# A change to a kernel

A Trainium2 kernel in raw Bass. Each change is traced through the code before it is run; then its result is given, and at the end why.

## The inputs

The reference program's inputs, by name, type and shape:

~~~text
x: float32 [16, 128, 128]
ctx_1024: float32 [16, 128, 128]
fside_BxS2_0: float32 [16, 128]
itok_BxS2_0_7: int32 [16, 128]
mask_BxS2_bf0: bool [16, 128]
L0_attn_w_qkv: float32 [128, 384]
L0_attn_w_out: float32 [128, 128]
L0_xattn_Wq: float32 [128, 128]
L0_xattn_Wk_b: float32 [8, 128, 128]
L0_xattn_Wv_b: float32 [8, 128, 128]
L0_xattn_Wo: float32 [128, 128]
L0_xattn_bo: float32 [128]
L0_ffn_in_proj_w: float32 [384, 128]
L0_ffn_in_proj_b: float32 [384]
L0_ffn_out_proj_w: float32 [128, 128]
L0_ffn_out_proj_b: float32 [128]
L0_ffn_ln1_g: float32 [128]
L0_ffn_ln1_b: float32 [128]
L0_ffn_ln2_g: float32 [128]
L0_ffn_ln2_b: float32 [128]
L0_ffn_wg: float32 [128, 8]
L0_ffn_w1: float32 [8, 128, 512]
L0_ffn_b1: float32 [8, 512]
L0_ffn_w2: float32 [8, 512, 128]
L0_ffn_b2: float32 [8, 128]
~~~

## The kernel

This version passes the check below. Parts that the changes do not touch are left out, as marked.

~~~python
import numpy as np
import concourse.bass as bass
from concourse import mybir
from contextlib import ExitStack
B, S, D = 16, 128, 128
H, HD = 16, 8
NBUCKET = 8
MH, MHD = 4, 32
E, FF = 8, 512
CAP = B * S // E
EPS = 1e-5
MASKED = float(2 ** 100)
QUADS = 4
T = 2 * B
PERIODS = range(-3, T + 6)
# ... lines 16 to 32 stand in the diff
    nloads = [0]
    NPOS = S // B
    st = ExitStack()
    with st:
        def sb(name, shape, dt=f32):
            return st.enter_context(nc.sbuf_tensor(name, shape, dt))
# ... lines 39 to 42 left out
        wq_sb = sb("wq_sb", [128, D])
        wkv_sb = sb("wkv_sb", [128, NBUCKET, 2 * D])
# ... lines 45 to 50 left out
        wg_sb = sb("wg_sb", [128, E])
# ... lines 52 to 55 left out
        ident = sb("ident", [128, 128])
        causal = sb("causal", [128, 2, QUADS, 128], bf16)
        ident_bf = sb("ident_bf", [128, 128], bf16)
        samepos = sb("samepos", [128, 128], bf16)
        before = sb("before", [128, 128], bf16)
        ones_bf = sb("ones_bf", [128, 128], bf16)
        rank = sb("rank", [128, B, E])
# ... lines 63 to 72 stand in the diff
        padT_words = sb("padT_words", [128, B // 4], mybir.dt.int32)
        negpadT = sb("negpadT", [128, B])
        y1T = sb("y1T", [128, B, S])
# ... lines 76 to 82 stand in the diff
        veps = sb("veps", [128, 1])
        minus_half = sb("minus_half", [128, 1])
# ... lines 85 to 92 stand in the diff
        negsel = sb("negsel", [128, QUADS, S], f32r)
        p_sb = sb("p_sb", [128, 2, QUADS, QUADS, S])
        m_sb = sb("m_sb", [128, 2, QUADS, QUADS])
        pT = sb("pT", [128, 2, QUADS, QUADS, S])
        oT = sb("oT", [128, 2, 2 * S])
        rden = sb("rden", [128, H])
        o_sb = sb("o_sb", [128, 2, D])
        ofT = sb("ofT", [128, S])
        loop_room = p_sb[:, :, :, :, :].rearrange("p u j r k -> p (u j r k)")
# ... lines 102 to 119 stand in the diff
        ve16 = sb("ve16", [128, B])
        half16 = sb("half16", [128, B])
        rs16 = sb("rs16", [128, B])
        spare = wkv_sb[:, :, :].rearrange("p e n -> p (e n)")
# ... lines 124 to 133 left out
        kept = over_wkv(B * E, E)
        keptT = over_wkv(128)
        crep = over_wkv(D)
        b1w2 = over_wkv(E * D, D)
# ... lines 138 to 156 stand in the diff
            f_sum f_drec f_divided f_pT_done f_pT_copied f_pv_done aT_ready f_proj_done z_ready w_ready y1_ready
            y1T_done y1T_copied logits_done route_step shifted gexp_ready pick_ready gate_ready place_done
# ... lines 159 to 164 stand in the diff
            return v.unsqueeze(2).broadcast_to([128, B, E])
        def group(g):
            return slice(32 * g, 32 * g + 32)
        def v_slots(t):
# ... lines 169 to 188 stand in the diff
            sp.dma_start(padT_words[:, :], padT).then_inc(s["times_in"], 16)
            sp.dma_start(wq_sb[:, :], wq).then_inc(s["xw_in"], 16)
            sp.dma_start(w_out_sb[:, 1, :], wo).then_inc(s["xw_in"], 16)
            sp.dma_start(bo_rows[:, :], bo.partition_broadcast(128)).then_inc(s["xw_in"], 16)
            loads = [(w1t_sb[:, :, :, :], w1t.rearrange("e (c p) d -> p e c d", p=128)),
                     (w2_sb[:, :, :, :], w2.rearrange("e (c p) d -> p e c d", p=128)),
# ... lines 195 to 209 stand in the diff
                  .then_inc(s["stored"], 16)
# ... lines 211 to 216 stand in the diff
            dve.memset(m_pad[:, :], 0.0).then_inc(s["ones_ready"], 1)
            dve.memset(vaug, 0.0).then_inc(s["ones_ready"], 1)
# ... lines 219 to 222 left out
            dve.wait_ge(s["consts_in"], 48)
# ... lines 224 to 245 left out
            def norm_rows(t):
# ... lines 247 to 249 left out
                dve.tensor_scalar(xn[:, :], x_sb[:, t % B, :], mv[:, 0:1], rstd[:, :],
                                  ALU.subtract, ALU.mult).then_inc(s["xn_ready"], 1)
            def spread(dst, rows):
                return dve.tensor_tensor(dst, rows.unsqueeze(1).broadcast_to([128, QUADS, S]),
                                         heads[:, 0, :].unsqueeze(2).broadcast_to([128, QUADS, S]), ALU.mult)
# ... lines 255 to 264 stand in the diff
                spread(kTm[:, t % 2, :, :], keysT(t)).then_inc(s["kTm_ready"], 1)
            def queries_by_head(t):
                dve.wait_ge(s["qk_copied"], t + 1)
                if t >= 2:
                    for g in range(QUADS):
                        dve.wait_ge(sT_done[g], t - 1)
                spread(qTm[:, t % 2, :, :], qk_sb[:, t % 2, 0, :]).then_inc(s["qTm_ready"], 1)
# ... lines 272 to 281 left out
            def divide(t):
# ... lines 283 to 288 left out
                dve.tensor_tensor(o_sb[:, t % 2, :].rearrange("p (h d) -> p h d", d=HD), o16[:, :, 0:HD],
                                  rden[:, :].unsqueeze(2).broadcast_to([128, H, HD]),
                                  ALU.mult).then_inc(s["o_ready"], 1)
            def residual(t):
                if t >= B:
                    dve.wait_ge(s["bo_added"], t - B + 1)
# ... lines 295 to 308 stand in the diff
                                  ALU.mult, ALU.add).then_inc(s["negpad_ready"], 1)
                dve.tensor_scalar(negpadT[:, :], padT_words[:, :].bitcast(mybir.dt.uint8), MASKED, -MASKED,
                                  ALU.mult, ALU.add).then_inc(s["negpad_ready"], 1)
                dve.wait_ge(s["negpad_ready"], 2)
            def cross_masks(b):
                dve.scalar_tensor_tensor(xmask[:, b, :], tk[:, b, :], tq[:, b:b + 1], negpad[:, b, :],
                                         ALU.is_le, ALU.mult).then_inc(s["xmask_ready"], 1)
                dve.tensor_scalar(xmaskT[:, b, :], tk[:, b, :], tq[:, b:b + 1], negpadT[:, b:b + 1],
                                  ALU.is_ge, ALU.mult).then_inc(s["xmaskT_ready"], 1)
# ... lines 318 to 330 left out
            for p in PERIODS:
# ... lines 332 to 358 left out
                    y0_rows(p - Y0_ROWS)
                if p == B - 4:
# ... lines 361 to 371 stand in the diff
                    cross_masks(p - 3)
                if live(p + 1):
                    maxima(p + 1)
            for i in range(4):
                dve.wait_ge(s["qk_done"], 2 * i + 2)
                if i % 2 == 0:
                    dve.wait_ge(s["kblk_zeroed"], i // 2 + 1)
                for j in range(MH - 1):
                    rows = slice(MHD * j, MHD * (j + 1))
# ... lines 381 to 474 left out
        def _(pool):
            pool.wait_ge(s["ones_ready"], 8)
            def norm_power(t):
                pool.wait_ge(s["veps_ready"], t + 1)
                if t >= 1:
# ... lines 480 to 498 stand in the diff
                    pool.wait_ge(s["xw_in"], 48)
                pool.wait_ge(s["xn_ready"], t + 1)
                rows = x_sb[:, t % B, :]
                pool.tensor_tensor(rows, rows, bo_rows[:, :], ALU.add).then_inc(s["bo_added"], 1)
# ... lines 503 to 506 left out
            for p in PERIODS:
                if live(p + 3):
# ... lines 509 to 527 stand in the diff
            pool.wait_ge(s["y0_ready"], B)
            pool.tensor_tensor(x_sb[:, :, :], x_sb[:, :, :], ln_rows[:, 3, :].unsqueeze(1).broadcast_to([128, B, D]),
                               ALU.add).then_inc(s["xb_ready"], 1)
            pool.wait_ge(s["f_xT_done"], B)
            pool.tensor_tensor(y0, y0, ob_rows[:, :].unsqueeze(1).broadcast_to([128, B, D]), ALU.add)\
# ... lines 533 to 552 left out
        def _(act):
# ... lines 554 to 569 left out
            def exp_group(t, g):
# ... lines 571 to 573 left out
                act.activation(pT[:, t % 2, g, :, :], quad[4 + g], ACT.Exp).then_inc(s["exped"], 1)
            def copy_heads(t):
# ... lines 576 to 578 left out
                act.copy(oT[:, t % 2, :], bank[4][:, 0:2 * S]).then_inc(s["oT_copied"], 1)
            def copy_qk(t):
                act.wait_ge(s["qkv_done"], t + 1)
# ... lines 582 to 592 stand in the diff
                if t >= 3:
# ... lines 594 to 608 stand in the diff
            for p in PERIODS:
                if live(p):
                    turn_max(p)
                if live(p + 2):
# ... lines 613 to 618 stand in the diff
                if live(p - 1):
                    copy_heads(p - 1)
                if live(p + 2):
# ... lines 622 to 629 stand in the diff
                    y0T_copy(p - Y0_TURN)
            act.wait_ge(s["ffn_w_in"], 16 * nloads[0])
            act.wait_ge(s["w_ffq_ready"], 2)
            for i in range(4):
# ... lines 634 to 636 left out
                rows = slice(MHD * (MH - 1), MHD * MH)
# ... lines 638 to 644 left out
            for m in range(B + 4):
                if m < B:
                    act.wait_ge(s["f_least_ready"], m + 1)
                    for r in range(QUADS):
                        ins = act.activation(p_sb[:, (m // 4) % 2, m % 4, r, :], quad[m % 4][:, r, :], ACT.Exp,
# ... lines 650 to 665 left out
            for b in range(B):
                act.wait_ge(s["y1T_done"], b + 1)
                act.copy(y1T[:, b, :], bank[4 + b % 2][:, 0:128]).then_inc(s["y1T_copied"], 1)
                if b in (1, 9):
                    half = b // 9
# ... lines 671 to 682 left out
        def _(pe):
# ... lines 684 to 696 left out
            def turn_o(t):
# ... lines 698 to 700 left out
                for i in range(2):
                    mm = pe.transpose(bank[3][:, S * i:S * (i + 1)], oT[:, t % 2, S * i:S * (i + 1)], ident[:, :])
# ... lines 703 to 714 left out
            def scores_by_key(t):
                pe.wait_ge(s["qTm_ready"], t + 1)
                if t >= 1:
                    pe.wait_ge(s["exped"], 4 * t)
                if t >= 2:
# ... lines 720 to 728 stand in the diff
                    pe.wait_ge(s["f_xT_copied"], t - Y0_TURN)
                if t >= B:
                    pe.wait_ge(s["xmaskT_ready"], t - B + 1)
# ... lines 732 to 741 left out
            def less_max(t):
                pe.wait_ge(s["mT_copied"], t + 1)
                for j in range(QUADS):
                    for g in range(QUADS):
                        mm = pe.matmul(quad[4 + g][:, j, :], negsel[group(g), j, :], mT[group(g), :],
# ... lines 747 to 749 left out
            def scores_by_query(t):
                pe.wait_ge(s["kTm_ready"], t + 1)
                if t == 0:
                    pe.wait_ge(s["consts_in"], 48)
                if t >= B:
                    pe.wait_ge(s["xmask_ready"], t - B + 1)
                for g in (0, 1, 3, 2):
                    if g == 0 and t >= 1:
# ... lines 758 to 763 stand in the diff
                        pe.wait_ge(s["resid_done"], t - 3)
                    if t >= B:
                        pe.matmul(quad[g], ident_bf[:, :],
                                  xmask[:, t - B, :].unsqueeze(1).broadcast_to([128, QUADS, S]),
                                  start=True, stop=False, skip_group_check=True)
# ... lines 769 to 774 left out
            def weighted_sum(t):
# ... lines 776 to 780 left out
                for i in range(2):
                    for w in range(2):
                        for c in range(QUADS):
                            h = 8 * i + 2 * c + w
                            mm = pe.matmul(quad[4][32 * c:32 * c + 32, i, :], vaug[:, t % 3, h, :],
                                           pT[:, t % 2, h // 4, h % 4, :], start=(w == 0), stop=(w == 1),
                                           skip_group_check=True)
                mm.then_inc(s["pv_done"], 1)
            def project_qkv(t):
                pe.wait_ge(s["xnT_copied"], t + 1)
                if t >= 2:
                    pe.wait_ge(s["exped"], 4 * (t - 2) + 2)
                elif t == 1:
                    pe.wait_ge(s["qk_copied"], 1)
# ... lines 795 to 797 left out
                if t < B:
                    for a in range(2):
# ... lines 800 to 806 stand in the diff
                if t == 0:
                    pe.wait_ge(s["attn_w_in"], 16)
                if t == B:
# ... lines 810 to 827 stand in the diff
                else:
                    pe.wait_ge(s["m_copied"], i)
                pe.wait_ge(s["exped"], min(4 * p + 4, 4 * T))
                for e in range(2 * i, 2 * i + 2):
                    for c in range(FC):
                        mm = pe.matmul(quad[7][:, e % 2, :], w1t_sb[:, e, c, :], w2_sb[:, e, c, :],
                                       start=(c == 0), stop=(c == FC - 1))
                mm.then_inc(s["m_done"], 1)
            def y0T_turn(b, p):
                pe.wait_ge(s["y0_ready"], b + 1)
                pe.wait_ge(s["exped"], min(4 * p + 3, 4 * T))
                if b >= 1:
                    pe.wait_ge(s["f_xT_copied"], b)
                pe.transpose(bank[6][:, 0:128], y0[:, b, :], ident[:, :]).then_inc(s["f_xT_done"], 1)
            for p in PERIODS:
                if live(p):
# ... lines 844 to 849 stand in the diff
                    turn_heads(p - 3)
# ... lines 851 to 858 left out
                if live(p - 1):
# ... lines 860 to 867 stand in the diff
                    y0T_turn(p - Y0_TURN, p)
# ... lines 869 to 871 left out
            pe.wait_ge(s["oT_copied"], T)
            pe.wait_ge(s["resid_done"], T)
            pe.wait_ge(s["o_ready"], T)
            pe.wait_ge(s["mT_copied"], T)
            pe.wait_ge(s["exped"], 4 * T)
            for i in range(4):
# ... lines 878 to 884 left out
                for g in range(4 * i, 4 * i + 4):
                    mm = pe.matmul(quad[4 + i][:, g % 4, :], y0T[:, g, :], inw_sb[:, 2 * D:3 * D],
# ... lines 887 to 892 left out
            for m in range(B + 4):
                if m < B:
# ... lines 895 to 898 left out
                    pe.matmul(quad[m % 4], qT[:, m, :], kblk(slice(0, 128), m, 1)[:, 0], start=False, stop=True,
                              skip_group_check=True).then_inc(s["f_s_done"], 1)
                n = m - 3
                if 0 <= n < B:
# ... lines 903 to 905 left out
                    for r in range(QUADS):
                        mm = pe.transpose(quad[4 + n % 2][:, r, :], p_sb[:, (n // 4) % 2, n % 4, r, :], ident[:, :])
                    mm.then_inc(s["f_pT_done"], 1)
                n = m - 4
                if n >= 0:
# ... lines 911 to 914 left out
                    for j in range(MH):
                        mm = pe.matmul(quad[6 + i % 2][MHD * j:MHD * (j + 1), n % 4, :],
# ... lines 917 to 954 left out
            for k in range(1, B):
                mm = pe.matmul(bank[7][:, k * E:B * E], ones_bf[:, :], picks[:, 0:(B - k) * E],
# ... lines 957 to 963 left out
            for m in range(B + 1):
                if m < B:
                    if m >= 2:
                        pe.wait_ge(s["gated"], m - 1)
                    for e in range(E):
                        row = m * E + e
                        mm = pe.matmul(quad[2 * (m % 2) + e // 4][:, e % 4, :],
# ... lines 971 to 983 left out
def kernel(**inputs):
# ... lines 985 to 988 left out
    a = {k: _np.asarray(v) for k, v in inputs.items()}
    import ml_dtypes
    bf = ml_dtypes.bfloat16
# ... lines 992 to 1001 stand in the diff
        "w_out": a["L0_attn_w_out"],
        "wq": a["L0_xattn_Wq"],
        "wkv": _np.concatenate([a["L0_xattn_Wk_b"], a["L0_xattn_Wv_b"]], axis=2),
        "wo": a["L0_xattn_Wo"],
# ... lines 1006 to 1023 left out
        "c_causal": _np.stack([_np.stack([_np.where(flip * (32 * c + p[:, None] % 32 - p) >= 0, 0.0, -MASKED)
                                          for c in range(4)], axis=1) for flip in (1, -1)], axis=1).astype(bf),
        "c_samepos": _np.where(p[:, None] % 8 == p[None, :] % 8, 0.0, MASKED).astype(bf),
        "c_before": (p[:, None] < p[None, :]).astype(bf),
# ... lines 1028 to 1033 stand in the diff
    arrays = {k: _np.ascontiguousarray(v) for k, v in arrays.items()}
    nc = _bacc.Bacc("TRN2", target_bir_lowering=False, num_devices=1)
# ... lines 1036 to 1041 stand in the diff
~~~

## The check

Each version is built for the chip and then run in the instruction-level simulator with its race detector on. The run must end, and the outputs must be finite and agree with the reference within bounds. A version can fail by a data race, a semaphore race, a deadlock, NaN or inf, wrong values, a read of memory that it has not written, or a refusal by the build. The simulator fills memory that was never written with NaN and refuses most reads of bytes that still belong to an earlier tile.

## Change 1, to the kernel above

~~~diff
--- before.py
+++ after.py
@@ -16,17 +16,18 @@
 Y0_STATS, Y0_ROWS, Y0_TURN = 20, 21, 22
 def live(t):
     return 0 <= t < T
-def kv_halves(p):
-    if p < 3:
-        return []
-    double = range(4, 15, 2)
-    first = p - 3 + sum(d < p for d in double)
-    return [n for n in range(first, first + 1 + (p in double)) if n < 2 * B]
-KV_PERIOD = {n: p for p in PERIODS for n in kv_halves(p)}
-def decoder_kernel(nc, x, ctxT, fside, fsideT, itok, pad, padT, w_qkv, w_out, wq, wkv, wo, bo,
+SORT_TILES = 23
+SORT_GROUP = 3
+SORT_GROUPS = 8
+SORT_FROM = 5
+def sort_group(p):
+    return p - SORT_FROM if 0 <= p - SORT_FROM < SORT_GROUPS else None
+def tiles_of(i):
+    return range(SORT_GROUP * i, min(SORT_GROUP * (i + 1), SORT_TILES))
+def decoder_kernel(nc, x, ctx, fside, fsideT, itokT, pad, padT, w_qkv, w_out, wq, wkv, wo, bo,
                    inw, inb, ow, ob, g1, be1, g2, be2, wg, w1t, b1t, w2, b2,
                    c_ident, c_ident_bf, c_heads, c_causal, c_samepos, c_before, c_rank,
-                   c_batchof, c_pick_expert, out):
+                   c_batchof, c_pick_expert, c_sort, ctx_sorted, kv_sorted, out):
     f32, f32r, bf16 = mybir.dt.float32, mybir.dt.float32r, mybir.dt.bfloat16
     ALU, ACT, AX = mybir.AluOpType, mybir.ActivationFunctionType, mybir.AxisListType
     FC = FF // 128
@@ -63,10 +64,13 @@
         batchof = sb("batchof", [128, B])
         heads = sb("heads", [128, 2, QUADS])
         x_sb = sb("x_sb", [128, B, D])
-        ctx_sb = sb("ctx_sb", [128, B, S])
-        itok_i = sb("itok_i", [128, B, S], mybir.dt.int32)
-        itok_bf = sb("itok_bf", [128, B, S], bf16)
-        onehot = sb("onehot", [128, B, NBUCKET, S], bf16)
+        ctx_sb = sb("ctx_sb", [128, B, D])
+        y0 = sb("y0", [128, B, D])[:, :, :]
+        room = sb("room", [128, 4 * B * S])
+        itokT_i = sb("itokT_i", [128, B], mybir.dt.int32)
+        sort_c = sb("sort_c", [128, 112])
+        slot_i = sb("slot_i", [128, B], mybir.dt.int32)
+        tile_bucket = sb("tile_bucket", [128, 24], mybir.dt.int32)
         tk = sb("tk", [128, B, S])
         tq = sb("tq", [128, B])
         pad_words = sb("pad_words", [128, B, S // 4], mybir.dt.int32)
@@ -76,7 +80,7 @@
         both_masks = y1T[:, :, :].rearrange("p b s -> p (b s)").bitcast(bf16)\
             .rearrange("p (a b s) -> p a b s", a=2, b=B)
         xmask, xmaskT = both_masks[:, 0], both_masks[:, 1]
-        negpad = itok_i[:, :, :].rearrange("p b s -> p (b s)").bitcast(bf16)[:, 0:B * S]\
+        negpad = y0[:, :, :].rearrange("p b s -> p (b s)").bitcast(bf16)[:, 0:B * S]\
             .rearrange("p (b s) -> p b s", b=B)
         stats = sb("stats", [128, 6])
         mv = sb("mv", [128, 2])
@@ -85,8 +89,8 @@
         rstd = sb("rstd", [128, 1])
         xn = sb("xn", [128, D])
         xnT = sb("xnT", [128, S])
-        cm = sb("cm", [128, 2, NBUCKET, S])
-        kv_sb = sb("kv_sb", [128, 2, B, D])
+        kv_sb = sb("kv_sb", [128, B, 2 * D])
+        mexp = sb("mexp", [128, E, D])
         qk_sb = sb("qk_sb", [128, 2, 2, S])
         m_pad = sb("m_pad", [128, 128])
         mT = sb("mT", [128, S], f32r)
@@ -102,18 +106,33 @@
         kTm, qTm = (loop_room[:, 1024 * i:1024 * (i + 1)].rearrange("p (u j k) -> p u j k", u=2, j=QUADS)
                     for i in range(2))
         vaug = loop_room[:, 2048:3584].rearrange("p (u h c) -> p u h c", u=3, h=H)
-        free = onehot[:, :, :, :].rearrange("p b e s -> p (b e s)").bitcast(f32)
-        spans = [free[:, i * B * S:(i + 1) * B * S].rearrange("p (b s) -> p b s", b=B) for i in range(4)]
+        spans = [room[:, i * B * S:(i + 1) * B * S].rearrange("p (b s) -> p b s", b=B) for i in range(4)]
         y0T, qT, z16, aT = spans
-        y0 = itok_i[:, :, :].bitcast(f32)
+        srt = room[:, 0:3072].rearrange("p (t d) -> p t d", d=D)
+        kv_stage = room[:, 3072:4608].rearrange("p (u t n) -> p u t n", u=2, t=SORT_GROUP)
+        srtT = room[:, 4608:4992].rearrange("p (t k) -> p t k", k=S)
+        zeros = room[:, 4992:5120]
+        counted = room[:, 5120:5256]
+        hotT = room[:, 5256:5320].bitcast(bf16).rearrange("p (b e) -> p b e", e=NBUCKET)
+        bucket_sums = room[:, 5320:5324].bitcast(bf16)
+        itok_f = room[:, 5324:5340]
+        over = room[:, 5340:5468].rearrange("p (e i) -> p e i", e=NBUCKET)
+        ntiles, first, beyond = (room[:, 5468 + 8 * i:5476 + 8 * i] for i in range(3))
+        earlier = room[:, 5492:5556].rearrange("p (e f) -> p e f", e=NBUCKET)
+        spot = room[:, 5556:5684].rearrange("p (b e) -> p b e", e=NBUCKET)
+        slot_f = room[:, 5684:5700]
+        passed = room[:, 5700:5892].rearrange("p (t e) -> p t e", e=NBUCKET)
+        bucket_f = room[:, 5892:5916]
+        bucket_no = sort_c[:, 0:8]
+        steps_of_128 = sort_c[:, 8:24]
+        before_e = sort_c[:, 24:88].rearrange("p (e f) -> p e f", e=NBUCKET)
+        tile_no = sort_c[:, 88:112]
         y1 = tk[:, :, :]
         vM = ctx_sb[:, :, :]
         prod = pT[:, :, :, :, :].rearrange("p u j r q -> p u (j r q)")[:, :, 0:E * D]\
             .rearrange("p u (e d) -> p u e d", e=E)
-        mexp = cm[:, 0, :, :]
         cblk = p_sb[:, 0, :, :, :].rearrange("p j r k -> p (j r) k")
-        pick_expert = itok_bf[0:E, :, :].rearrange("p b s -> p (b s)").bitcast(f32)\
-            .rearrange("p (e r) -> p e r", e=E)
+        pick_expert = sb("pick_expert", [E, E, 128])
         pick_all = sb("pick_all", [E, 128])
         st16 = sb("st16", [128, B, 6])
         mv16 = sb("mv16", [128, B, 2])
@@ -138,19 +157,20 @@
         keptT_bf = sb("keptT_bf", [128, 128], bf16)
         pick_bf = sb("pick_bf", [128, B, E], bf16)
         def kblk(rows, g, n):
-            half = (kv_sb[rows, :, :, :].rearrange("p a b c -> p (a b c)"),
+            half = (kv_sb[rows, :, :].rearrange("p b n -> p (b n)"),
                     w1t_sb[rows, :, :, :].rearrange("p a b c -> p (a b c)"))[g // 8]\
                 .rearrange("p (g j s) -> p g j s", g=B // 2, j=MH)
             return half[:, g % 8:g % 8 + n]
         ps = st.enter_context(nc.psum_tensor("ps", [128, 8, 512], f32))
         bank = [ps[:, i, :] for i in range(8)]
         quad = [b.rearrange("p (r k) -> p r k", r=QUADS) for b in bank]
-        names = """ident_in consts_in itok_in wkv_in times_in x_in x_rest_in wqkv_in attn_w_in ctx_in xw_in
+        names = """ident_in consts_in sort_in zeros_ready zero_rows sort_step counting counts_done counts_copied slots_ready
+            buckets_ready scattered sorted_in sorted_rest_in wkv_even wkv_odd srtT_done srtT_copied kvs_done kvs_copied kvs_even_stored
+            kvs_odd_stored kv_in_0 kv_in_1 kv_in_2 kv_in_3 kv_in_4 kv_in_5 kv_in_6 kv_in_7 times_in x_in x_rest_in wqkv_in attn_w_in ctx_in xw_in
             ffn_w_in ones_ready wq_ready w_ffq_ready bn_step veps_ready pow_done xn_ready xT_done xnT_copied
             qkv_done qk_copied v_copied v_placed kTm_ready qTm_ready s_low s_high max_low max_high mT_done
             mT_copied sT_0 sT_1 sT_2 sT_3 exped pv_done oT_copied oTT_done den_done o_ready fT_done
-            fT_copied proj_done resid_done bo_added itok_ready onehot_step negpad_ready xmask_ready
-            xmaskT_ready cm_ready kv_done kv_copied
+            fT_copied proj_done resid_done bo_added negpad_ready xmask_ready xmaskT_ready
             stored m_done m_copied cb_done b1w2_ready crep_done
             crep_copied st_step mv_step ve_ready rs_ready y0_ready y0_biased f_xT_done f_xT_copied
             qk_done qT_ready kblk_zeroed k_ready k_last_ready v_done v_ready f_s_done f_least_ready f_exped
@@ -159,6 +179,9 @@
             kept_ready keptT_done keptT_copied cblk_ready xb_ready hot_done gated ffn_done out_rows""".split()
         assert len(names) == len(set(names))
         s = {n: sem(n) for n in names}
+        wkv_in = [s["wkv_even"], s["wkv_odd"]]
+        kvs_stored = [s["kvs_even_stored"], s["kvs_odd_stored"]]
+        kv_in = [s[f"kv_in_{i}"] for i in range(B // 2)]
         sT_done = [s["sT_0"], s["sT_1"], s["sT_2"], s["sT_3"]]
         block = st.enter_context(nc.Block())
         def bcast(v):
@@ -169,20 +192,24 @@
             pairs = vaug[:, t % 3, :, :].rearrange("p h c -> p (h c)").rearrange("p (m c) -> p m c", c=64)
             return bass.AP(pairs.tensor, pairs.offset, [list(pairs.ap[0]), [64, H // 2], [48, 2], [1, HD]])
         def keysT(t):
-            return kv_sb[:, 0, t - B, :] if t >= B else qk_sb[:, t % 2, 1, :]
+            return qk_sb[:, t % 2, 1, :]
         @block.sync
         def _(sp):
             sp.dma_start(x_sb[:, 0:4, :], x[0:4].rearrange("b s d -> s b d")).then_inc(s["x_in"], 16)
             sp.dma_start(w_qkv_sb[:, :], w_qkv).then_inc(s["wqkv_in"], 16)
             sp.dma_start(ident[:, :], c_ident).then_inc(s["ident_in"], 16)
             sp.dma_start(heads[:, :, :], c_heads).then_inc(s["consts_in"], 16)
+            sp.dma_start(itokT_i[:, :], itokT).then_inc(s["sort_in"], 16)
+            sp.dma_start(sort_c[:, :], c_sort).then_inc(s["sort_in"], 16)
+            sp.dma_start(before[:, :], c_before).then_inc(s["sort_in"], 16)
             sp.dma_start(causal[:, :, :, :], c_causal).then_inc(s["consts_in"], 16)
             sp.dma_start(ident_bf[:, :], c_ident_bf).then_inc(s["consts_in"], 16)
             sp.dma_start(x_sb[:, 4:B, :], x[4:B].rearrange("b s d -> s b d")).then_inc(s["x_rest_in"], 16)
             sp.dma_start(w_out_sb[:, 0, :], w_out).then_inc(s["attn_w_in"], 16)
-            sp.dma_start(itok_i[:, :, :], itok.partition_broadcast(128)).then_inc(s["itok_in"], 16)
-            sp.dma_start(ctx_sb[:, :, :], ctxT.rearrange("b d s -> d b s")).then_inc(s["ctx_in"], 16)
-            sp.dma_start(wkv_sb[:, :, :], wkv.rearrange("e d n -> d e n")).then_inc(s["wkv_in"], 16)
+            sp.dma_start(ctx_sb[:, :, :], ctx.rearrange("b s d -> s b d")).then_inc(s["ctx_in"], 16)
+            sp.wait_ge(s["zeros_ready"], 1)
+            sp.dma_start(ctx_sorted.rearrange("(t p) d -> p t d", p=128),
+                         zeros.unsqueeze(1).broadcast_to([128, 24, D])).then_inc(s["zero_rows"], 16)
             sp.dma_start(tk[:, :, :], fside.partition_broadcast(128)).then_inc(s["times_in"], 16)
             sp.dma_start(tq[:, :], fsideT).then_inc(s["times_in"], 16)
             sp.dma_start(pad_words[:, :, :], pad.partition_broadcast(128)).then_inc(s["times_in"], 16)
@@ -195,15 +222,33 @@
                      (b1t_sb[:, :, :], b1t.rearrange("(c p) e -> p c e", p=128)), (b2_sb[:, :], b2),
                      (inw_sb[:, :], inw), (inb_col[:, :], inb), (ow_sb[:, :], ow),
                      (ob_rows[:, :], ob.partition_broadcast(128)),
-                     (wg_sb[:, :], wg), (samepos[:, :], c_samepos), (before[:, :], c_before),
+                     (wg_sb[:, :], wg), (samepos[:, :], c_samepos),
                      (rank[:, :, :], c_rank), (batchof[:, :], c_batchof),
                      (pick_all[:, :], c_pick_expert[:, E, :])]
             loads += [(ln_rows[:, i, :], v.partition_broadcast(128)) for i, v in enumerate((g1, be1, g2, be2))]
             for dst, src in loads:
                 sp.dma_start(dst, src).then_inc(s["ffn_w_in"], 16)
-            sp.wait_ge(s["onehot_step"], 4 * NBUCKET)
-            sp.dma_start(pick_expert, c_pick_expert[:, 0:E, :]).then_inc(s["ffn_w_in"], 16)
+            sp.dma_start(pick_expert[:, :, :], c_pick_expert[:, 0:E, :]).then_inc(s["ffn_w_in"], 16)
             nloads[0] = len(loads) + 1
+            def bucket_weights(i):
+                for t in tiles_of(i):
+                    e = sp.value_load(tile_bucket[0:1, t:t + 1], min_val=0, max_val=NBUCKET - 1)
+                    sp.dma_start(wkv_sb[:, t % 8, :], wkv[bass.ds(e, 1), :, :].rearrange("o d n -> d (o n)"))\
+                      .then_inc(wkv_in[i % 2], 16)
+            sp.wait_ge(s["buckets_ready"], 1)
+            bucket_weights(0)
+            bucket_weights(1)
+            sp.wait_ge(s["scattered"], 16 * B)
+            rows = ctx_sorted[0:128 * SORT_TILES].rearrange("(t p) d -> p t d", p=128)
+            sp.dma_start(srt[:, 0:6, :], rows[:, 0:6]).then_inc(s["sorted_in"], 16)
+            sp.dma_start(srt[:, 6:SORT_TILES, :], rows[:, 6:]).then_inc(s["sorted_rest_in"], 16)
+            for i in range(SORT_GROUPS):
+                n = len(tiles_of(i))
+                sp.wait_ge(s["kvs_copied"], 2 * i + n - 1)
+                rows = kv_sorted[384 * i:384 * i + 128 * n].rearrange("(t p) n -> p t n", p=128)
+                sp.dma_start(rows, kv_stage[:, i % 2, 0:n, :]).then_inc(kvs_stored[i % 2], 16)
+                if i + 2 < SORT_GROUPS:
+                    bucket_weights(i + 2)
             for i in range(B // 2):
                 sp.wait_ge(s["out_rows"], 2 * i + 2)
                 sp.dma_start(out[2 * i:2 * i + 2].rearrange("b s d -> s b d"), y0[:, 2 * i:2 * i + 2, :])\
@@ -211,6 +256,7 @@
             sp.wait_ge(s["stored"], 16 * (B // 2))
         @block.vector
         def _(dve):
+            dve.memset(zeros, 0.0).then_inc(s["zeros_ready"], 1)
             dve.memset(minus_half[:, :], -0.5).then_inc(s["ones_ready"], 1)
             dve.memset(half16[:, :], -0.5).then_inc(s["ones_ready"], 1)
             dve.memset(ones_bf[:, :], 1.0).then_inc(s["ones_ready"], 1)
@@ -255,10 +301,7 @@
             def keys_by_head(t):
                 if t == 0:
                     dve.wait_ge(s["consts_in"], 48)
-                if t < B:
-                    dve.wait_ge(s["qk_copied"], t + 1)
-                else:
-                    dve.wait_ge(s["kv_copied"], 2 * (t - B) + 1)
+                dve.wait_ge(s["qk_copied"], t + 1)
                 if t >= 2:
                     dve.wait_ge(s["s_low"], 2 * t - 2)
                     dve.wait_ge(s["s_high"], 2 * t - 2)
@@ -295,14 +338,43 @@
                 dve.wait_ge(s["proj_done"], t + 1)
                 rows = x_sb[:, t % B, :]
                 dve.tensor_tensor(rows, rows, bank[2][:, 128:256], ALU.add).then_inc(s["resid_done"], 1)
-            def one_hots(i, e0, e1):
-                if i == 0 and e0 == 0:
-                    dve.wait_ge(s["itok_in"], 16)
-                    dve.tensor_copy(itok_bf[:, :, :], itok_i[:, :, :]).then_inc(s["itok_ready"], 1)
-                    dve.wait_ge(s["itok_ready"], 1)
-                for e in range(e0, e1):
-                    dve.tensor_scalar(onehot[:, 4 * i:4 * i + 4, e, :], itok_bf[:, 4 * i:4 * i + 4, :],
-                                      float(e), None, ALU.is_equal).then_inc(s["onehot_step"], 1)
+            def bucket_hots():
+                dve.wait_ge(s["sort_in"], 48)
+                dve.tensor_copy(itok_f, itokT_i[:, :]).then_inc(s["sort_step"], 1)
+                dve.wait_ge(s["sort_step"], 1)
+                dve.tensor_tensor(hotT, itok_f.unsqueeze(2).broadcast_to([128, B, NBUCKET]),
+                                  bucket_no.unsqueeze(1).broadcast_to([128, B, NBUCKET]), ALU.is_equal)\
+                   .then_inc(s["counting"], 1)
+                dve.wait_ge(s["counting"], 1)
+                dve.tensor_reduce(over[:, :, 0], hotT.rearrange("p b e -> p e b"), AX.X, ALU.add)\
+                   .then_inc(s["sort_step"], 1)
+                dve.wait_ge(s["sort_step"], 2)
+                dve.tensor_copy(bucket_sums, over[:, :, 0]).then_inc(s["counting"], 1)
+            def bucket_slots():
+                done = [2]
+                def settle(ins):
+                    done[0] += 1
+                    ins.then_inc(s["sort_step"], 1)
+                    dve.wait_ge(s["sort_step"], done[0])
+                dve.wait_ge(s["counts_copied"], 1)
+                settle(dve.tensor_tensor(over, counted[:, 128:136].unsqueeze(2).broadcast_to([128, NBUCKET, 16]),
+                                         steps_of_128.unsqueeze(1).broadcast_to([128, NBUCKET, 16]), ALU.is_gt))
+                settle(dve.tensor_reduce(ntiles, over, AX.X, ALU.add))
+                settle(dve.tensor_tensor(earlier, ntiles.unsqueeze(1).broadcast_to([128, NBUCKET, NBUCKET]),
+                                         before_e, ALU.mult))
+                settle(dve.tensor_reduce(first, earlier, AX.X, ALU.add))
+                settle(dve.tensor_tensor(beyond, first, ntiles, ALU.add))
+                settle(dve.tensor_scalar(first, first, 128.0, None, ALU.mult))
+                settle(dve.tensor_tensor(spot, counted[:, 0:128].rearrange("p (b e) -> p b e", e=NBUCKET),
+                                         first.unsqueeze(1).broadcast_to([128, B, NBUCKET]), ALU.add))
+                settle(dve.tensor_tensor(spot, spot, hotT, ALU.mult))
+                settle(dve.tensor_reduce(slot_f, spot, AX.X, ALU.add))
+                dve.tensor_copy(slot_i[:, :], slot_f).then_inc(s["slots_ready"], 1)
+                settle(dve.tensor_tensor(passed, beyond.unsqueeze(1).broadcast_to([128, 24, NBUCKET]),
+                                         tile_no.unsqueeze(2).broadcast_to([128, 24, NBUCKET]), ALU.is_le))
+                settle(dve.tensor_reduce(bucket_f, passed, AX.X, ALU.add))
+                dve.tensor_scalar(tile_bucket[:, :], bucket_f, float(NBUCKET - 1), None, ALU.min)\
+                   .then_inc(s["buckets_ready"], 1)
             def pad_masks():
                 dve.wait_ge(s["times_in"], 64)
                 dve.tensor_scalar(negpad, pad_words[:, :, :].bitcast(mybir.dt.uint8), MASKED, -MASKED,
@@ -361,11 +433,10 @@
                     dve.wait_ge(s["xw_in"], 48)
                     dve.tensor_scalar(wq_sb[:, :], wq_sb[:, :], HD ** -0.5, None, ALU.mult)\
                        .then_inc(s["wq_ready"], 1)
-                if p in (1, 2):
-                    one_hots(0, 4 * p - 4, 4 * p)
-                if p in (4, 5, 10, 11, 16, 17):
-                    half = p % 6 - 4
-                    one_hots(p // 6 + 1, 4 * half, 4 * half + 4)
+                if p == -2:
+                    bucket_hots()
+                if p == 0:
+                    bucket_slots()
                 if p == 3:
                     pad_masks()
                 if 0 <= p - 3 < B:
@@ -480,19 +551,23 @@
                     pool.wait_ge(s["xn_ready"], t)
                 pool.tensor_tensor(rstd[:, :], veps[:, :], minus_half[:, :], ALU.pow)\
                     .then_inc(s["pow_done"], 1)
-            def bucket_ctx(b):
-                pool.wait_ge(s["onehot_step"], NBUCKET * (b // 4 + 1))
+            def scatter_ctx(b):
                 if b == 0:
                     pool.wait_ge(s["ctx_in"], 16)
-                if b >= 2:
-                    pool.wait_ge(s["kv_done"], 2 * b - 2)
-                pool.tensor_tensor(cm[:, b % 2, :, :], onehot[:, b, :, :],
-                                   ctx_sb[:, b, :].unsqueeze(1).broadcast_to([128, NBUCKET, S]),
-                                   ALU.mult).then_inc(s["cm_ready"], 1)
+                    pool.wait_ge(s["zero_rows"], 16)
+                    pool.wait_ge(s["slots_ready"], 1)
+                pool.indirect_dma_start(ctx_sorted[:, :], bass.IndirectOffsetOnAxis(slot_i[:, b:b + 1], 0),
+                                        ctx_sb[:, b, :], None).then_inc(s["scattered"], 16)
+            def gather_kv(b):
+                if b == 0:
+                    for done in kvs_stored:
+                        pool.wait_ge(done, 16 * SORT_GROUPS // 2)
+                pool.indirect_dma_start(kv_sb[:, b, :], None, kv_sorted[:, :],
+                                        bass.IndirectOffsetOnAxis(slot_i[:, b:b + 1], 0)).then_inc(kv_in[b // 2], 16)
             def v_place(t):
-                pool.wait_ge(s["kv_copied"], 2 * (t - B) + 2)
+                pool.wait_ge(kv_in[(t - B) // 2], 32)
                 pool.wait_ge(s["pv_done"], t - 2)
-                pool.tensor_copy(v_slots(t), kv_sb[:, 1, t - B, :].rearrange("p (m w d) -> p m w d", w=2, d=HD))\
+                pool.tensor_copy(v_slots(t), kv_sb[:, t - B, D:2 * D].rearrange("p (m w d) -> p m w d", w=2, d=HD))\
                     .then_inc(s["v_placed"], 1)
             def add_bo(t):
                 if t == B:
@@ -509,19 +584,20 @@
                     norm_power(p + 3)
                 if 0 <= p - Y0_STATS < B:
                     y0_power(p - Y0_STATS)
-                for b in range(B):
-                    if p == KV_PERIOD[2 * b] - 1:
-                        bucket_ctx(b)
+                if 1 <= p < 4:
+                    for b in range(5 * p - 5, 5 * p if p < 3 else B):
+                        scatter_ctx(b)
+                if SORT_FROM + SORT_GROUPS <= p < SORT_FROM + SORT_GROUPS + 8:
+                    for b in range(2):
+                        gather_kv(2 * (p - SORT_FROM - SORT_GROUPS) + b)
                 if B <= p + 1 < T:
                     v_place(p + 1)
                 if B <= p + 3 < T:
                     add_bo(p + 3)
                 if p == T:
-                    pool.wait_ge(s["kTm_ready"], T)
                     pool.wait_ge(s["v_placed"], B)
-                    for g in range(QUADS):
-                        pool.wait_ge(sT_done[g], T)
-                    pool.memset(kv_sb[:, :, :, :], 0.0).then_inc(s["kblk_zeroed"], 1)
+                    pool.wait_ge(s["qkv_done"], T)
+                    pool.memset(kv_sb[:, :, :], 0.0).then_inc(s["kblk_zeroed"], 1)
             pool.wait_ge(s["m_done"], 4)
             pool.memset(w1t_sb[:, :, :, :], 0.0).then_inc(s["kblk_zeroed"], 1)
             pool.wait_ge(s["ffn_w_in"], 16 * nloads[0])
@@ -582,11 +658,8 @@
                 if t >= 2:
                     act.wait_ge(s["qTm_ready"], t - 1)
                     act.wait_ge(s["kTm_ready"], t - 1)
-                if t < B:
-                    act.copy(qk_sb[:, t % 2, :, :], bank[5][:, 0:2 * S].rearrange("p (a k) -> p a k", a=2))\
-                       .then_inc(s["qk_copied"], 1)
-                else:
-                    act.copy(qk_sb[:, t % 2, 0, :], bank[5][:, 0:S]).then_inc(s["qk_copied"], 1)
+                act.copy(qk_sb[:, t % 2, :, :], bank[5][:, 0:2 * S].rearrange("p (a k) -> p a k", a=2))\
+                   .then_inc(s["qk_copied"], 1)
             def place_v(t):
                 if t == 0:
                     act.wait_ge(s["ones_ready"], 8)
@@ -594,15 +667,29 @@
                     act.wait_ge(s["pv_done"], t - 2)
                 act.copy(v_slots(t), bank[5][:, 2 * S:3 * S].rearrange("p (m w d) -> p m w d", w=2, d=HD))\
                    .then_inc(s["v_copied"], 1)
-            def kv_copy(n, slot):
-                act.wait_ge(s["kv_done"], n + 1)
-                act.copy(kv_sb[:, n % 2, n // 2, :], bank[7 - slot][:, 0:S]).then_inc(s["kv_copied"], 1)
+            def copy_counts():
+                act.wait_ge(s["counts_done"], 1)
+                act.copy(counted, bank[7][:, 0:136]).then_inc(s["counts_copied"], 1)
+            def copy_sorted(i):
+                n = len(tiles_of(i))
+                act.wait_ge(s["srtT_done"], i + 1)
+                if i >= 1:
+                    act.wait_ge(s["kvs_done"], 2 * i)
+                act.copy(srtT[:, 0:n, :], quad[1][:, 1:1 + n, :]).then_inc(s["srtT_copied"], 1)
+            def kvs_copy(i):
+                if i >= 2:
+                    act.wait_ge(kvs_stored[i % 2], 16 * (i // 2))
+                act.wait_ge(s["kvs_done"], 2 * i + 1)
+                act.copy(kv_stage[:, i % 2, 0:2, :], bank[6].rearrange("p (t n) -> p t n", t=2))\
+                   .then_inc(s["kvs_copied"], 1)
+                act.wait_ge(s["kvs_done"], 2 * i + 2)
+                n = len(tiles_of(i))
+                if n > 2:
+                    act.copy(kv_stage[:, i % 2, 2, :], bank[7][:, 0:2 * D]).then_inc(s["kvs_copied"], 1)
             def expert_copy(i):
                 act.wait_ge(s["m_done"], i + 1)
                 act.copy(mexp[:, 2 * i:2 * i + 2, :], quad[7][:, 0:2, :]).then_inc(s["m_copied"], 1)
             def y0T_copy(b):
-                if b == 0:
-                    act.wait_ge(s["cm_ready"], B // 4)
                 act.wait_ge(s["f_xT_done"], b + 1)
                 act.copy(y0T.rearrange("p g (b j) -> p g b j", j=NPOS)[:, :, b, :],
                          bank[6][:, 0:128].rearrange("p (g j) -> p g j", j=NPOS)).then_inc(s["f_xT_copied"], 1)
@@ -613,6 +700,10 @@
                     turn_xn(p + 2)
                 if live(p - 3):
                     turn_heads(p - 3)
+                if p == -1:
+                    copy_counts()
+                if sort_group(p) is not None:
+                    copy_sorted(sort_group(p))
                 if live(p):
                     for g in range(QUADS):
                         exp_group(p, g)
@@ -622,8 +713,8 @@
                     copy_qk(p + 2)
                     if p + 2 < B:
                         place_v(p + 2)
-                for slot, n in enumerate(kv_halves(p)):
-                    kv_copy(n, slot)
+                if sort_group(p) is not None:
+                    kvs_copy(sort_group(p))
                 if T - 3 <= p < T + 1:
                     expert_copy(p - (T - 3))
                 if 0 <= p - Y0_TURN < B:
@@ -720,9 +811,10 @@
                     pe.wait_ge(s["oT_copied"], t - 1)
                 pe.wait_ge(s["qk_copied"], min(t + 2, T))
                 pe.wait_ge(s["v_copied"], min(t + 2, B))
-                kv_now = sum(len(kv_halves(p)) for p in range(t))
-                if kv_now:
-                    pe.wait_ge(s["kv_copied"], kv_now)
+                if t == 0:
+                    pe.wait_ge(s["counts_copied"], 1)
+                if sort_group(t - 1) is not None:
+                    pe.wait_ge(s["kvs_copied"], 2 * sort_group(t - 1) + len(tiles_of(sort_group(t - 1))) - 1)
                 if t > T - 3:
                     pe.wait_ge(s["m_copied"], t - (T - 3))
                 if t > Y0_TURN:
@@ -758,6 +850,8 @@
                         pe.wait_ge(s["mT_copied"], t)
                     if g == 1:
                         pe.wait_ge(s["xnT_copied"], min(t + 2, T))
+                        if sort_group(t - 1) is not None:
+                            pe.wait_ge(s["srtT_copied"], sort_group(t - 1) + 1)
                     if g == 3 and t >= 3:
                         pe.wait_ge(s["o_ready"], t - 2)
                     if g == 2 and t >= 4:
@@ -800,7 +894,9 @@
                         pe.matmul(quad[5][:, a, :], w_qkv_sb[:, a * D:(a + 1) * D], xnT[:, :], start=True, stop=True)
                     mm = pe.matmul(quad[5][:, 2, :], xnT[:, :], w_qkv_sb[:, 2 * D:3 * D], start=True, stop=True)
                 else:
-                    mm = pe.matmul(quad[5][:, 0, :], wq_sb[:, :], xnT[:, :], start=True, stop=True)
+                    pe.matmul(quad[5][:, 0, :], wq_sb[:, :], xnT[:, :], start=True, stop=True)
+                    pe.wait_ge(kv_in[(t - B) // 2], 32)
+                    mm = pe.transpose(quad[5][:, 1, :], kv_sb[:, t - B, 0:D], ident[:, :])
                 mm.then_inc(s["qkv_done"], 1)
             def project_out(t):
                 pe.wait_ge(s["fT_copied"], t + 1)
@@ -810,18 +906,36 @@
                     pe.wait_ge(s["xw_in"], 48)
                 pe.matmul(bank[2][:, 128:256], ofT[:, :], w_out_sb[:, t // B, :], start=True, stop=True)\
                   .then_inc(s["proj_done"], 1)
-            def bucket_kv(n, slot, p):
-                b = n // 2
-                if n == 0:
-                    pe.wait_ge(s["wkv_in"], 16)
-                pe.wait_ge(s["cm_ready"], b + 1)
-                pe.wait_ge(s["exped"], 4 * p + 4)
-                for e in range(NBUCKET):
-                    w = wkv_sb[:, e, (n % 2) * D:(n % 2 + 1) * D]
-                    ctx = cm[:, b % 2, e, :]
-                    lhsT, rhs = (ctx, w) if n % 2 else (w, ctx)
-                    mm = pe.matmul(bank[7 - slot][:, 0:S], lhsT, rhs, start=(e == 0), stop=(e == NBUCKET - 1))
-                mm.then_inc(s["kv_done"], 1)
+            def count_buckets():
+                pe.wait_ge(s["counting"], 2)
+                hots = hotT.rearrange("p b e -> p (b e)")
+                pe.matmul(bank[7][:, 0:128], before[:, :], hots, start=True, stop=False, skip_group_check=True)
+                for k in range(1, B):
+                    pe.matmul(bank[7][:, k * NBUCKET:128], ones_bf[:, :], hots[:, 0:128 - k * NBUCKET],
+                              start=False, stop=(k == B - 1), skip_group_check=True)
+                pe.matmul(bank[7][:, 128:136], ones_bf[:, :], bucket_sums, start=True, stop=True,
+                          skip_group_check=True).then_inc(s["counts_done"], 1)
+            def turn_sorted(i):
+                if i == 0:
+                    pe.wait_ge(s["sorted_in"], 16)
+                if i == 2:
+                    pe.wait_ge(s["sorted_rest_in"], 16)
+                for a, t in enumerate(tiles_of(i)):
+                    mm = pe.transpose(quad[1][:, 1 + a, :], srt[:, t, :], ident[:, :])
+                mm.then_inc(s["srtT_done"], 1)
+            def sorted_kv(i, p):
+                pe.wait_ge(s["srtT_copied"], i + 1)
+                tiles = tiles_of(i)
+                pe.wait_ge(wkv_in[i % 2], 16 * sum(len(tiles_of(n)) for n in range(i % 2, i + 1, 2)))
+                for a, t in enumerate(tiles):
+                    if a != 1:
+                        pe.wait_ge(s["exped"], 4 * p + 3 + a // 2)
+                    where = bank[6 + a // 2][:, (a % 2) * 2 * D:(a % 2 + 1) * 2 * D]
+                    mm = pe.matmul(where, srtT[:, a, :], wkv_sb[:, t % 8, :], start=True, stop=True)
+                    if a == 1:
+                        mm.then_inc(s["kvs_done"], 2 if len(tiles) == 2 else 1)
+                    if a == 2:
+                        mm.then_inc(s["kvs_done"], 1)
             def experts(i, p):
                 if i == 0:
                     pe.wait_ge(s["ffn_w_in"], 16 * nloads[0])
@@ -844,6 +958,8 @@
                     turn_max(p)
                 if live(p + 2):
                     turn_xn(p + 2)
+                if sort_group(p) is not None:
+                    turn_sorted(sort_group(p))
                 if live(p - 2):
                     turn_o(p - 2)
                 if live(p - 3):
@@ -860,8 +976,10 @@
                     weighted_sum(p - 1)
                 if live(p + 2):
                     project_qkv(p + 2)
-                for slot, n in enumerate(kv_halves(p)):
-                    bucket_kv(n, slot, p)
+                if p == -2:
+                    count_buckets()
+                if sort_group(p) is not None:
+                    sorted_kv(sort_group(p), p)
                 if T - 3 <= p < T + 1:
                     experts(p - (T - 3), p)
                 if 0 <= p - Y0_TURN < B:
@@ -992,10 +1110,10 @@
     p = _np.arange(128)
     arrays = {
         "x": a["x"],
-        "ctxT": a["ctx_1024"].transpose(0, 2, 1),
+        "ctx": a["ctx_1024"],
         "fside": a["fside_BxS2_0"],
         "fsideT": a["fside_BxS2_0"].T,
-        "itok": a["itok_BxS2_0_7"],
+        "itokT": a["itok_BxS2_0_7"].T,
         "pad": a["mask_BxS2_bf0"].view(_np.int32),
         "padT": _np.ascontiguousarray(a["mask_BxS2_bf0"].T).view(_np.int32),
         "w_qkv": a["L0_attn_w_qkv"],
@@ -1028,6 +1146,9 @@
         "c_rank": _np.broadcast_to(_np.arange(E, 0, -1, dtype=_np.float32), (128, B, E)),
         "c_batchof": (p[:, None] // E == _np.arange(B)[None, :]).astype(_np.float32),
     }
+    row = _np.concatenate([_np.arange(8), 128 * _np.arange(16),
+                           (_np.arange(8)[:, None] > _np.arange(8)).reshape(64), _np.arange(24)])
+    arrays["c_sort"] = _np.broadcast_to(row, (128, 112)).astype(_np.float32)
     rows = _np.eye(E)[:, None, None, :] * _np.eye(E)[:, :, None, None]
     rows = _np.concatenate([rows, rows.sum(axis=1, keepdims=True)], axis=1)
     arrays["c_pick_expert"] = _np.broadcast_to(rows, (E, E + 1, B, E)).reshape(E, E + 1, 128).astype(_np.float32)
@@ -1036,6 +1157,8 @@
     args = {k: nc.dram_tensor(k, v.shape, _mybir.dt.from_np(v.dtype), kind="ExternalInput").ap()
             for k, v in arrays.items()}
     out = nc.dram_tensor("out", (B, S, D), _mybir.dt.float32, kind="ExternalOutput").ap()
-    decoder_kernel(nc, **args, out=out)
+    ctx_sorted = nc.dram_tensor("ctx_sorted", (24 * S, D), _mybir.dt.float32, kind="Internal").ap()
+    kv_sorted = nc.dram_tensor("kv_sorted", (24 * S, 2 * D), _mybir.dt.float32, kind="Internal").ap()
+    decoder_kernel(nc, **args, ctx_sorted=ctx_sorted, kv_sorted=kv_sorted, out=out)
     r = _run(nc, [arrays], core_ids=[0])
     return r.results[0]["out"]
~~~

### Trace

1. The hunks in order.
- Constants: `kv_halves` gives way to `SORT_TILES=23`, three tiles per group, eight groups, periods 5 to 12.
- Buffers: `itok_i`, `itok_bf`, `onehot` and `cm` go. `y0`, `room`, `mexp`, `pick_expert`, `itokT_i`, `sort_c`, `slot_i` and `tile_bucket` come. `kv_sb` becomes [128, 16, 256].
- SP: a zero fill of `ctx_sorted`, bucket weights by register, sorted loads, stores to `kv_sorted`.
- DVE: `bucket_hots` at p=-2, `bucket_slots` at p=0.
- Pool: scatter at p=1..3, gather at p=13..20, a new memset guard.
- ACT: `copy_counts`, `copy_sorted` (bank 1), `kvs_copy` (banks 6 and 7), a two-part `copy_qk`.
- PE: counts in bank 7, `turn_sorted` in `quad[1][:, 1..3]`, `sorted_kv` in banks 6 and 7, K transposes in bank 5.
- Host: `ctx`, `itokT`, `c_sort`, two internal DRAM tensors.

2. Space: 8+4+32+8 KiB leave. 8 (`y0`) + 32 (`room`) + 4 (`mexp`) + 4 (`pick_expert`) KiB and under 1 KiB of small tensors come in. The total shrinks. Inside `room`, `srt` ends at 3072, `kv_stage` at 4608 (2·3·256=1536), `srtT` at 4992, `zeros` at 5120, `counted` at 5256, and `bucket_f` at 5916 < 8192. No overlap.

3. Are the slots right? The count matmul with `before` gives earlier partitions of the same b. For k=1 the columns 8:128 add all of b-1; for k=15 the last 8 columns add b=0. `counted[128:136]` holds totals; `bucket_sums` is at most 16, exact in bf16. `ntiles` counts i with total > 128i, that is a ceiling. `before_e[e,f]` is 1 for e > f, so `first` sums the earlier buckets. At most 16+7=23 tiles arise, so slots stay below 2944. `bucket_f` counts buckets with `beyond <= t`, and `ALU.min` with 7 caps the unused tiles. `sort_step` is 2 before `done = [2]`, so `settle` waits 3, 4 and so on. The values agree.

4. Counting order: DVE waits `sort_in` 48 (three loads) and increments `counting` to 2. PE waits 2 at p=-2, ACT copies at p=-1, and DVE waits `counts_copied` at p=0. PE at t=0 also waits `counts_copied` before writing over bank 7. No ring of waits is visible.

5. DRAM: `zeros_ready` precedes the fill; the scatter waits `zero_rows` 16, `slots_ready` and `ctx_in`. Scatter trips are b=0..4, 5..9 and 10..15. SP waits 16·16=256 before reading, so all sixteen have landed. The Trainium skill warns that a partial count on a shared DMA semaphore proves nothing, but this waits for the full sum. Unused rows hold zeros.

6. Weights: groups 0 and 1 fill slots 0..5. After group 0 is copied, group 2 fills tiles 6, 7, 8, that is slots 6, 7, 0; group 1 uses 3..5. For i=3, group 5 holds tiles 15..17, slots 7, 0, 1, while group 4 uses 12..14, slots 4..6. Parity semaphores separate adjacent groups: group 2 waits 16·6=96 on the even one, and group 7 waits 16·(3+3+3+2)=176 on the odd one. That agrees with what is issued.

7. Copy counts: group 0 has n=3, so SP waits 0+3-1=2. Group 7 has n=2, so the wait is 14+1=15, and ACT makes one increment there. PE increments `kvs_done` by 2 at a=1 in that group, so ACT's waits of 15 and 16 are both met. `kv_stage[i%2]` is rewritten after `kvs_stored` reaches 16·(i//2), which closes its reuse. Each parity ends at 64, and the gather waits `16 * SORT_GROUPS // 2` = 64.

8. Banks 6 and 7: a=0 waits `exped` 4p+3, a=2 waits 4p+4, so the exponential has left each bank. ACT reads bank 6 while PE may write a=2 in bank 7, a different bank. The next `scores_by_key(t)` waits 2i+n-1 copies. These two banks are clean.

9. Bank 1: is ACT still reading it when `turn_sorted` writes? The PE body of `turn_xn` is left out, but `scores_by_query` says `if g == 1: pe.wait_ge(s["xnT_copied"], min(t + 2, T))`, and the new code skips column block 0 (`quad[1][:, 1 + a, :]`). Both place the turned `xn` in `quad[1][:, 0]`. PE's period is `turn_xn(p + 2)` followed at once by `turn_sorted(sort_group(p))`.

10. Period 6, i=1, by hand. PE transposes `xn` for t=8 and raises `xT_done`. ACT, in `turn_xn(8)`, reads bank 1 into `xnT` and then raises `xnT_copied`. PE goes on into `turn_sorted(1)`: its waits are only for i==0 (`sorted_in`) and i==2 (`sorted_rest_in`), so i=1 has none. Three transposes write bank 1, columns 128..511, while ACT reads columns 0..127 on all partitions. The `xnT_copied` wait stands only later, in `scores_by_query(7)`, g=1.

11. Could another edge order them? `srtT_copied` and ACT's `kvs_done` wait hold ACT's later copy, not PE's transposes. The waits in `turn_xn` come before its own transpose, so they cannot cover the copy of its result. `turn_o` and `turn_heads` come after. The bytes are disjoint, yet the Trainium skill's PSUM page states that a TensorE write and a ScalarE access to one bank and quadrant collide even at disjoint columns, and asks for guards by bank. The suspicion stands for i=1 and for i=3..7.

12. Remaining places. K: `kv_in[(t-B)//2]` at 32 covers both gathers, and the gather at p=13 precedes `project_qkv(16)` at p=14. The transpose of [S, D] gives [D, S], and `copy_qk` copies both halves, so `keysT` reads a written `qk_sb`. V is placed from columns D:2D after the same wait. The memset of `kv_sb` waits `qkv_done` T and `v_placed` B, its two readers. `negpad` in `y0` ends with the masks at p=18, before `y0_rows` at p=21. `y0T` over `srt` starts at p=22, after the last PE read at p=12.

13. Weighing: arithmetic, DMA counts and buffer reuse all close. One fault remains, the unordered PE write and ACT read in bank 1 at disjoint columns, present in most sorting periods. The forecast is a PSUM bank conflict reported as a data race. The doubt is whether the detector compares banks or only bytes; by bytes the version would be expected to pass, with correct values.

Verdict before the run: it fails with a data race (chance of passing: 47 in 100).

### Result

The version failed with a data race.

~~~text
PsumBankConflict: PSUM bank conflict (core 0): Activation READ(ps) and the earlier PE WRITE(ps) both use PSUM bank 1, partitions 0-31, and nothing orders them: the earlier instruction is PE instruction #429 and engine Activation is only synchronized with PE instructions through #426.
Prior Instruction I-4408 :  PE Matmult out=[dt.float32@ps_set+896:[[4096, 128], [1, 128]]] in=[dt.float32@ident_set:[[128, 128], [1, 128]], dt.float32@room_set+256:[[8192, 128], [1, 128]]] start_tensor_calc=True stop_tensor_calc=True is_transpose=True tile_size=(128, 128) tile_position=(0, 0)  update:S[srtT_done]++1
Current Instruction I-2799 : ACT TensorCopy wait:S[qkv_done]>=7 out=[dt.float32@xnT_set:[[128, 128], [1, 128]]] in=[dt.float32@ps_set+512:[[4096, 128], [1, 128]]]  update:S[xnT_copied]++1
~~~

## Trying a fix

Steps 9 to 11 found it. PE #429 writes `ps_set+896`, `quad[1][:, 3]`, from `room_set+256`, tile 2: group 0 at period 5. Activation reads `ps_set+512` for t=7. Group 0 races too; `sorted_in` does not order this ACT read. `turn_sorted` must wait for that copy.

~~~diff
--- before.py
+++ after.py
@@ -917,4 +917,5 @@
                           skip_group_check=True).then_inc(s["counts_done"], 1)
             def turn_sorted(i):
+                pe.wait_ge(s["xnT_copied"], SORT_FROM + i + 3)
                 if i == 0:
                     pe.wait_ge(s["sorted_in"], 16)
~~~

Group i runs at period p = 5 + i, and the copy for t = p + 2 makes `xnT_copied` p + 3: 8 to 15. `scores_by_query` already waits for this count later. ACT reaches that copy before `copy_sorted`, needing only PE work issued earlier, so no ring of waits appears. The gathers and K transposes come after the first failure and may still hide a fault; otherwise a pass is likely. Chance of passing: 80 in 100.

The patched version passed the check.

The pass confirms that waiting for `xnT_copied` before the sorted transposes cures the race; the patched version was not run on a chip. The wait covers all eight groups and gives up the overlap of these transposes with ACT's copy of the turned `xn`. The forecast's "needing only PE work issued earlier" rests partly on ACT's left-out `turn_xn` and `turn_max`; the run ended without a deadlock.

## Why change 1 failed

The deciding rule comes from the Trainium skill's PSUM page: accesses by two engines to one bank and quadrant must be ordered, even at disjoint columns. Before change 1 no sorted transposes wrote bank 1, and `scores_by_query` waited for `xnT_copied` at `g == 1`. A chip would be at risk too: the page reports error 1004 and mostly wrong data for overlapping accesses. This kernel was not run on a chip.

The trace in hindsight. The forecast was right, and steps 9 to 11 decided it by tracing bank 1 past the disjoint columns.

Step 11's scope is false: "stands for i=1 and for i=3..7" leaves out groups 0 and 2. The waits on `sorted_in` and `sorted_rest_in` order DMA loads, not ACT's copy. Step 13's "most sorting periods" should likewise be all eight. Step 11 also says that `srtT_copied` holds ACT's later copy, but the printed waits on it are PE's, in `sorted_kv` and `scores_by_query`; its conclusion stands, since ACT raises it for a group only after that group's transposes. In the patched version the new wait holds for every group.

Step 11's statement about the waits in `turn_xn`, and the place of the turned `xn` in step 9, rested on left-out lines; the message confirms the place. The doubt in step 13 is settled: between two engines in PSUM the detector compares bank and quadrant, not only bytes.

To carry over. When a change adds a PE write to a PSUM bank and quadrant that another engine may still be reading, look for a wait, direct or through a chain of other waits, that puts the end of that read before the new write. Disjoint columns of the bank do not supply it, nor does a wait on a DMA that is not itself ordered after the read.
